# Packing each block's edge inputs into one tile and one load, and merging the two source-row loads, in a two-layer GNN kernel

A Trainium2 kernel in raw Bass, reviewed for correctness before it was run.

## The reference

~~~python
import numpy as np
import jax
import jax.numpy as jnp
def _softmax(x, axis=-1):
    return jax.nn.softmax(x, axis=axis)
def _gelu(x):
    return jax.nn.gelu(x, approximate=True)
def _silu(x):
    return jax.nn.silu(x)
def _sigmoid(x):
    return jax.nn.sigmoid(x)
def _layernorm(x, axis=-1, eps=1e-05):
    m = jnp.mean(x, axis=axis, keepdims=True)
    v = jnp.var(x, axis=axis, keepdims=True)
    return (x - m) / jnp.sqrt(v + eps)
def _scatter_add(tgt, idx, src, axis=0):
    return tgt.at[idx].add(src)
def _segment_sum(src, seg, n):
    return jax.ops.segment_sum(src, seg, n)
kernel_name = 'mk_gnn_resnorm_d2_gnn_r8_18dec5'
def setup_inputs(seed: int=0):
    np.random.seed(seed)
    _w = jnp.asarray
    def _rec_inputs():
        import jax
        import jax.numpy as jnp
        _gk = jax.random.key(seed)
        x = 0.0001712 + 1 * jax.random.normal(jax.random.fold_in(_gk, 1), (12500, 16), jnp.float32)
        src = jax.random.randint(jax.random.fold_in(_gk, 2), (400000,), 0, 12500, jnp.int32)
        dst = jax.random.randint(jax.random.fold_in(_gk, 3), (400000,), 0, 12500, jnp.int32)
        _o = jnp.argsort(dst, stable=True)
        src = src[_o]
        dst = dst[_o]
        edge_attr_16 = 2.32446e-05 + 1 * jax.random.normal(jax.random.fold_in(_gk, 12), (400000, 16), jnp.float32)
        edge_type_8 = jax.random.randint(jax.random.fold_in(_gk, 13), (400000,), 0, 8, jnp.int32)
        return (x, src, dst, edge_attr_16, edge_type_8)
    x, src, dst, edge_attr_16, edge_type_8 = _rec_inputs()
    def _L0_gnn_setup():
        import jax, jax.numpy as jnp
        import numpy as np
        N_NODES = 6250
        N_EDGES = 62500
        IN_F = 16
        OUT_F = 16
        E_DIM = 16
        key = jax.random.key(seed)
        k1, k2, k3, k4, k5 = jax.random.split(key, 5)
        feat = jax.random.normal(k1, (N_NODES, IN_F), dtype=jnp.float32)
        efeat = jax.random.normal(k2, (N_EDGES, E_DIM), dtype=jnp.float32)
        W_e = jax.random.normal(k3, (E_DIM, IN_F * OUT_F), dtype=jnp.float32) * (1.0 / np.sqrt(E_DIM))
        b_e = jnp.zeros((IN_F * OUT_F,), dtype=jnp.float32)
        bias = jnp.zeros((OUT_F,), dtype=jnp.float32)
        src = jax.random.randint(k4, (N_EDGES,), 0, N_NODES, dtype=jnp.int32)
        dst = jax.random.randint(k5, (N_EDGES,), 0, N_NODES, dtype=jnp.int32)
        return {'feat': feat, 'efeat': efeat, 'W_e': W_e, 'b_e': b_e, 'bias': bias, 'src': src, 'dst': dst}
    _L0_gnn_all = _L0_gnn_setup()
    _L0_gnn_in = {k: v for k, v in _L0_gnn_all.items() if k in ('W_e', 'b_e', 'bias')}
    del _L0_gnn_all
    def _L1_gnn_setup():
        import jax, jax.numpy as jnp
        import numpy as np
        N_NODES = 12500
        N_EDGES = 125000
        MSG_DIM = 16
        HID_DIM = 16
        N_EDGE_TYPE = 8
        key = jax.random.key(seed)
        ks = jax.random.split(key, 9)
        features = jax.random.normal(ks[0], (N_NODES, HID_DIM), dtype=jnp.float32)
        edge_src = jax.random.randint(ks[1], (N_EDGES,), 0, N_NODES, dtype=jnp.int32)
        edge_dst = jax.random.randint(ks[2], (N_EDGES,), 0, N_NODES, dtype=jnp.int32)
        edge_type = jax.random.randint(ks[3], (N_EDGES,), 0, N_EDGE_TYPE, dtype=jnp.int32)
        edge_emb = jax.random.normal(ks[4], (N_EDGE_TYPE, MSG_DIM * HID_DIM), dtype=jnp.float32) * 0.1
        s = 1.0 / np.sqrt(HID_DIM)
        w_ih = jax.random.uniform(ks[5], (3 * HID_DIM, MSG_DIM), minval=-s, maxval=s, dtype=jnp.float32)
        w_hh = jax.random.uniform(ks[6], (3 * HID_DIM, HID_DIM), minval=-s, maxval=s, dtype=jnp.float32)
        b_ih = jax.random.uniform(ks[7], (3 * HID_DIM,), minval=-s, maxval=s, dtype=jnp.float32)
        b_hh = jax.random.uniform(ks[8], (3 * HID_DIM,), minval=-s, maxval=s, dtype=jnp.float32)
        return {'features': features, 'edge_src': edge_src, 'edge_dst': edge_dst, 'edge_type': edge_type, 'edge_emb': edge_emb, 'w_ih': w_ih, 'w_hh': w_hh, 'b_ih': b_ih, 'b_hh': b_hh}
    _L1_gnn_all = _L1_gnn_setup()
    _L1_gnn_in = {k: v for k, v in _L1_gnn_all.items() if k in ('edge_emb', 'w_ih', 'w_hh', 'b_ih', 'b_hh')}
    del _L1_gnn_all
    return {'x': x, 'src': src, 'dst': dst, 'edge_attr_16': edge_attr_16, 'edge_type_8': edge_type_8, 'L0_gnn_W_e': _L0_gnn_in['W_e'], 'L0_gnn_b_e': _L0_gnn_in['b_e'], 'L0_gnn_bias': _L0_gnn_in['bias'], 'L1_gnn_edge_emb': _L1_gnn_in['edge_emb'], 'L1_gnn_w_ih': _L1_gnn_in['w_ih'], 'L1_gnn_w_hh': _L1_gnn_in['w_hh'], 'L1_gnn_b_ih': _L1_gnn_in['b_ih'], 'L1_gnn_b_hh': _L1_gnn_in['b_hh']}
def reference(x, src, dst, edge_attr_16, edge_type_8, L0_gnn_W_e, L0_gnn_b_e, L0_gnn_bias, L1_gnn_edge_emb, L1_gnn_w_ih, L1_gnn_w_hh, L1_gnn_b_ih, L1_gnn_b_hh):
    import jax
    import jax.numpy as jnp
    def _L0_gnn_ref(feat, efeat, W_e, b_e, bias, src, dst):
        import jax, jax.numpy as jnp
        import numpy as np
        N_NODES = 6250
        N_EDGES = 62500
        IN_F = 16
        OUT_F = 16
        E_DIM = 16
        E = efeat.shape[0]
        N, in_f = feat.shape
        out_f = bias.shape[0]
        ew = (efeat @ W_e + b_e).reshape(E, in_f, out_f)
        msg = jnp.einsum('ei,eio->eo', feat[src], ew)
        summed = jax.ops.segment_sum(msg, dst, num_segments=N)
        cnt = jax.ops.segment_sum(jnp.ones((E,), feat.dtype), dst, num_segments=N)
        neigh = summed / jnp.maximum(cnt, 1.0)[:, None]
        return neigh + bias
    def _L1_gnn_ref(features, edge_src, edge_dst, edge_type, edge_emb, w_ih, w_hh, b_ih, b_hh):
        import jax, jax.numpy as jnp
        import numpy as np
        N_NODES = 12500
        N_EDGES = 125000
        MSG_DIM = 16
        HID_DIM = 16
        N_EDGE_TYPE = 8
        n_nodes = features.shape[0]
        A = edge_emb[edge_type].reshape(-1, MSG_DIM, HID_DIM)
        h_src = features[edge_src]
        msg = jnp.einsum('emh,eh->em', A, h_src)
        m = jax.ops.segment_sum(msg, edge_dst, num_segments=n_nodes)
        gi = m @ w_ih.T + b_ih
        gh = features @ w_hh.T + b_hh
        i_r, i_z, i_n = jnp.split(gi, 3, axis=-1)
        h_r, h_z, h_n = jnp.split(gh, 3, axis=-1)
        r = jax.nn.sigmoid(i_r + h_r)
        z = jax.nn.sigmoid(i_z + h_z)
        n = jnp.tanh(i_n + r * h_n)
        h_new = (1.0 - z) * n + z * features
        return h_new
    x = _layernorm(x + _L0_gnn_ref(x, edge_attr_16, L0_gnn_W_e, L0_gnn_b_e, L0_gnn_bias, src, dst), axis=-1)
    x = _layernorm(x + _L1_gnn_ref(x, src, dst, edge_type_8, L1_gnn_edge_emb, L1_gnn_w_ih, L1_gnn_w_hh, L1_gnn_b_ih, L1_gnn_b_hh), axis=-1)
    return x
_drawn_inputs = setup_inputs
def setup_inputs(seed=0):
    import zlib
    import numpy as np
    out = dict(_drawn_inputs(seed))
    spreads = {'L0_gnn_b_e': (0.0, 0.1), 'L0_gnn_bias': (0.0, 0.1)}
    factors = {}
    for name, (base, spread) in spreads.items():
        noise = np.random.default_rng([zlib.crc32(name.encode()), seed]).standard_normal(out[name].shape)
        drawn = base * np.exp(spread * noise) if base else spread * noise
        out[name] = jnp.asarray(drawn.astype(out[name].dtype))
    for name, factor in factors.items():
        out[name] = (out[name] * factor).astype(out[name].dtype)
    return out
~~~

## The kernel before

This version passed the check below.

Parts that the change does not touch are left out, as marked.

~~~python
import concourse.bass as bass
from concourse import mybir
P = 128
F = 16
K2 = F * F
ALU = mybir.AluOpType
ACT = mybir.ActivationFunctionType
AX = mybir.AxisListType
F32 = mybir.dt.float32
F32R = mybir.dt.float32r
I32 = mybir.dt.int32
U16 = mybir.dt.uint16
BF16 = mybir.dt.bfloat16
G = 25
START = [0, 8, 15, G]
NS = len(START) - 1
LN_AT = (0, 12, 34, 56, 78, 98)
N_LN = len(LN_AT) - 1
PICKED = [4, 5, 6, 7, 13, 14, 21, 22, 23, 24, 20]
H = ((11, 11), (11, 11))
HM = max(max(h) for h in H)
SCUT = [[[sum(p < START[j] for p in PICKED[:h]) for j in range(NS + 1)] for h in hs] for hs in H]
HCUT = [[(0, 5, h) for h in hs] for hs in H]
NH = 2
RING = 6
TURN = (12, 12)
N_CAND = 4
FILL = (8, 8)
WARM = 10
FIRST_S = (8, 8)
S_AT, T_AT, R_AT = (4, 2), (5, 4), (6, 6)
GATHERED = [[[[g for g in range(START[j], START[j + 1]) if g not in PICKED[:h]] for j in range(NS)] for h in hs] for hs in H]
# ... lines 33 to 35 left out
FIRST_GATHERED = [[[g for g in range(START[j], START[j + 1]) if g not in PICKED[m:h[0]]] for j in range(NS)] for m, h in zip(MADE_0, H)]
FIRST_PAIRS = [(5, 6), (6, 8), (8, 10)] + ([(10, 11)] if H[1][0] == 11 else [])
assert all(c[1] == HALF_1 for c in HCUT[1])
SUMMED = [(0, 4), (4, 6), (6, 10), (10, 11)]
assert all(PICKED[t] == PICKED[a] + t - a for a, b in SUMMED for t in range(a, b))
PAIRS = [[[(t, min(t + 2, h)) for t in range(0, h, 2)] for h in hs] for hs in H]
AFTER_OWN = ([{4: 0, 5: 1, 6: 2, 7: 3, 8: 4, 11: 5, 12: 6}] * 2, [{5: 0, 6: 1, 9: 3, 10: 4, 12: 5}] * 2)
AFTER_SUMS = (10, 7)
AFTER_LAST = ([{0: 7, 1: 8, 2: 9, 3: 10}] * 2, [{0: 7, 1: 8, 2: 9, 4: 10}] * 2)
SUB = 4
GPAD = -(-G // SUB) * SUB
WN = 32
TC, NG = 5, 20
CHUNKS = (0, 1, 4, 2, 3)
PER_ROW = 98
ROW_MUL, ROW_SHIFT = 2675, 17
NG_MUL, NG_SHIFT = 205, 12
NG_LAST = PER_ROW - (TC - 1) * NG
assert 0 < NG_LAST <= NG and NG_LAST % 2 == 0 and CHUNKS[0] != TC - 1 != CHUNKS[-1] and all(n * NG_MUL >> NG_SHIFT == n // NG for n in range(PER_ROW))
BLK = P * G
LOG_WN = 5
ROW = 8
N_WIN = SUB
SUB_OF = [g % SUB for g in range(G)]
SUB_COLS = [SUB_OF.count(s) for s in range(SUB)]
COLUMN = [sum(SUB_COLS[:SUB_OF[g]]) + SUB_OF[:g].count(SUB_OF[g]) for g in range(G)]
FIRST_POS = [min(g for g in range(G) if SUB_OF[g] == s) for s in range(SUB)]
LAST_POS = [max(g for g in range(G) if SUB_OF[g] == s) for s in range(SUB)]
def build(nc, x, src, src_pick, dst, dst_rows_in, ea, etype, W_e, b_e, bias, A_t, w_ihT, w_hhT, b_ih, b_hh, out):
    N, NB = x.shape[0], src.shape[0]
    T = A_t.shape[0] // F
    assert NB % 2 == 1 and NB <= P and T * F == P
    R = P
    C = PER_ROW
    assert C == LN_AT[-1] and C * R >= N
    assert all((b - a - 1) * (F + 1) + P <= 512 for a, b in zip(LN_AT, LN_AT[1:]))
    ZW = K2 + 1 + F
    ZS = ZW + 1
    NPAD = N + P
    assert NPAD >= C * R
    N_MAX = (N - 1) // WN + 1
    AGG1 = 32
    ROWS1 = AGG1 + F
    FULL, LEFT = divmod(N, PER_ROW)
    assert FULL == P - 1 and 0 < LEFT < PER_ROW and (N // 2) * ROW_MUL < 2 ** 24
    assert all((n // 2) * ROW_MUL >> ROW_SHIFT == n // PER_ROW for n in range(N))
    GB = 7
    GC, GW = 4 * F, P
    n_gate = C // (2 * GB)
    N_HT = -(-C // 4)
    HT_OF = [int(g % 5 in (1, 3)) for g in range(N_HT)]
    OUT = ((0, 3), (3, 5), (5, 7))
    EARLY = OUT[1][1]
    assert OUT[-1][1] == n_gate
    SPAN_AT = max(ROW * NB, 2 * GB * P)
    assert SPAN_AT + ROW * NB <= BLK
    assert (GB - 1) * GC + GW <= 512 and n_gate * 2 * GB == C
    PB = 512
    ROW_SHARE = (0, 5, 10, 2 * GB)
    ROWS_AHEAD = 3
    assert ROWS_AHEAD * 2 * GB * P <= G * ZS and 2 * GB * P <= BLK and R == P
    h_dram = nc.dram_tensor("h_rows", [C * R, F], F32, kind="Internal").ap()
    span_dram = nc.dram_tensor("block_span", [NB, ROW], I32, kind="Internal").ap()
    mod_dram = nc.dram_tensor("src_mod_rows", [NB, HM * P], U16, kind="Internal").ap()
    grp_dram = nc.dram_tensor("src_grp", [NB, P * HM], I32, kind="Internal").ap()
    from contextlib import ExitStack
    with ExitStack() as ctx:
        def sb(name, shape, dt=F32):
            return ctx.enter_context(nc.sbuf_tensor(name, shape, dt))[tuple(slice(None) for _ in shape)]
        def ps(name, shape):
            return ctx.enter_context(nc.psum_tensor(name, shape, F32))[tuple(slice(None) for _ in shape)]
        def sem(name):
            return ctx.enter_context(nc.semaphore(name))
# ... lines 109 to 113 left out
        HALF = [max(c[j + 1] - c[j] for cs in HCUT for c in cs) for j in range(NH)]
        pick = [sb(f"pick{j}", [P, TC, HALF[j] * P], F32R) for j in range(NH)]
        dist = [sb(f"dist{j}", [P, max(HALF) * P], BF16) for j in range(TC)]
        chunk_node_i = sb("chunk_node_i", [P, TC], I32)
        chunk_node = sb("chunk_node", [P, TC])
        table_p = [sb(f"table_{n}", [P, PER_ROW * F], F32R) for n in ("hi", "lo")]
        neg_node = sb("neg_node", [P, TC])
        zero = sb("zero", [P, 1])
        grp = [sb(f"grp{b}", [P, HM], I32) for b in range(2)]
        grp_hot = sb("grp_hot", [P, HM, NG])
        cand = sb("cand", [P, N_CAND, F, NG])
        xs = [z[0][b][:, :, K2 + 1:ZW] for b in range(2)], [
            m[:, G * ZS - 2 - G * F:G * ZS - 2].rearrange("p (g f) -> p g f", f=F) for m in z_mem]
        idx = [sb(f"idx{b}", [P, G], I32) for b in range(2)]
        dstb = [sb(f"dstb{b}", [P, GPAD], I32) for b in range(2)]
        eab = [sb(f"eab{b}", [P, G, F]) for b in range(2)]
        typ = [sb(f"typ{b}", [P, G], I32) for b in range(2)]
        table = sb("table", [P, PER_ROW * F])
        dst_mem = sb("dst_mem", [P, BLK])
        dst_rows = dst_mem[0:NB, :].bitcast(I32)
        n_src = HM * P
        h = sb("h", [R, C, F])
        src_rows = h[:].rearrange("r c f -> r (c f)")[0:NB, 0:n_src].bitcast(I32)
        src_q, src_p, src_s, src_c = (z_mem[1][0:NB, n * n_src:(n + 1) * n_src].bitcast(I32) for n in range(4))
        src_out = onehot[1][0:NB, :, :].rearrange("p g w -> p (g w)")[:, 0:n_src // 2].bitcast(U16)
        span = sb("span", [NB, ROW], I32)
        span_hi = sb("span_hi", [NB, SUB], I32)
        span_row = dst_mem[0:1, SPAN_AT:SPAN_AT + ROW * NB].bitcast(I32).rearrange("p (b c) -> p b c", c=ROW)
        lo_i = dst_mem[:, 0:ROW * NB].bitcast(I32).rearrange("p (b c) -> p b c", c=ROW)
        lo_f = sb("lo_f", [P, NB, SUB])
        col_i = sb("col_i", [P, P], I32)
        col_f = sb("col_f", [P, P])
        ident = sb("ident", [P, P])
# ... lines 147 to 210 left out
        s_split = sem("s_split")
        s_first = sem("s_first")
        s_hi = sem("s_hi")
        s_loads = sem("s_loads")
        s_row = [sem(f"s_row_{e}") for e in ("dve", "act", "pool")]
        s_done = sem("s_done")
        L = []
        for k in range(2):
            L.append(dict(
                idx=[sem(f"l{k}_idx{b}") for b in range(2)],
                inp=[sem(f"l{k}_in{b}") for b in range(2)],
                src=[[sem(f"l{k}_src{b}_{j}") for j in range(NH)] for b in range(2)],
                grp=[sem(f"l{k}_grp{b}") for b in range(2)],
                got=[[sem(f"l{k}_got{b}_{u}") for u in range(NS)] for b in range(2)],
                picked=sem(f"l{k}_picked"), pick_act=sem(f"l{k}_pick_act"),
                dist=sem(f"l{k}_dist"),
                cand=sem(f"l{k}_cand"),
                hot_g=sem(f"l{k}_hot_g"), sel=sem(f"l{k}_sel"),
                z=sem(f"l{k}_z"), free=sem(f"l{k}_free"), coef=sem(f"l{k}_coef"), rel=sem(f"l{k}_rel"),
                rel_x=sem(f"l{k}_rel_x"), match_x=sem(f"l{k}_match_x"),
                match=sem(f"l{k}_match"), mm=sem(f"l{k}_mm"), mS=sem(f"l{k}_mS"),
# ... lines 232 to 234 left out
        def gates(g):
            j = g % 2 * 2
            return psN[0:R, j:j + 2, 0:GB * GC].rearrange("r j (c k) -> r j c k", k=GC)
        def ln_cols(g):
            return slice(LN_AT[g], LN_AT[g + 1])
        gate_rows = [z_mem[0][:, n * 2 * GB * P:(n + 1) * 2 * GB * P] for n in range(ROWS_AHEAD)] + [dst_mem[:, 0:2 * GB * P]]
        def rows_of_gate(g, n):
            c0, c1 = ROW_SHARE[n], ROW_SHARE[n + 1]
            to = gate_rows[g % len(gate_rows)][:, c0 * P:c1 * P].rearrange("p (c r) -> p c r", r=P)
            return to, nodeT[:, 0:C * P].rearrange("p (r c) -> p c r", c=C)[:, g * 2 * GB + c0:g * 2 * GB + c1, :]
        def gate_cols(g0, g1):
            return slice(g0 * 2 * GB, g1 * 2 * GB)
        def cols(t, c):
            return t[:, c:c + C * (R - 1) + 1:C]
        def rows_at(t, c0, c1):
            return t[0:2 * F, 0:C * R].rearrange("p (r c) -> p c r", c=C)[:, c0:c1, :]
# ... lines 251 to 281 left out
        def windows_of(eng, b):
            _, (n_win,) = nc.values_load_multi_w_load_instructions(
                span_row[0:1, bass.ds(b, 1), N_WIN:N_WIN + 1].rearrange("p a b -> p (a b)"), [eng.engine], min_val=0,
                max_val=N_MAX, skip_runtime_bounds_check_because="a count, worked out from the destinations")
            return n_win
        def counter(eng, name):
            at = eng.alloc_register(name)
            eng.reg_mov(at, 0)
            return at
        def for_each_window(eng, n_win, extra, body):
            with eng.Fori(1, n_win) as q:
# ... lines 293 to 297 left out
        def _(sp):
            def store_nodes(rows, tile, cs, s):
                p16 = FULL // 16 * 16
                for a, b in ((0, p16), (p16, FULL)):
                    sp.dma_start(rows[a * C:b * C, :].rearrange("(r c) f -> r c f", c=C)[:, cs, :], tile[a:b, cs, :]).then_inc(s, 16)
                if cs.start < LEFT:
                    c1 = min(cs.stop, LEFT)
                    sp.dma_start(rows[FULL * C + cs.start:FULL * C + c1, :].rearrange("(r c) f -> r c f", r=1),
                                 tile[FULL:P, cs.start:c1, :]).then_inc(s, 16)
            def load_idx(k, b, buf):
                sp.dma_start(idx[buf][:], src[bass.ds(b, 1), :].rearrange("a (p g) -> (a p) g", p=P)).then_inc(L[k]["idx"][buf], 16)
            def load(k, b, buf):
                s = L[k]["inp"][buf]
                sp.dma_start(dstb[buf][:], dst[bass.ds(b, 1), :].rearrange("a (p g) -> (a p) g", p=P)).then_inc(s, 16)
                if k == 0:
                    sp.dma_start(eab[buf][:].rearrange("p g f -> p (g f)"),
                                 ea[bass.ds(b, 1), :].rearrange("a (p n) -> (a p) n", p=P)).then_inc(s, 16)
                else:
                    sp.dma_start(typ[buf][:], etype[bass.ds(b, 1), :].rearrange("a (p g) -> (a p) g", p=P)).then_inc(s, 16)
            def load_half(k, b, buf, j):
                at = slice(HCUT[k][buf][j] * P, HCUT[k][buf][j + 1] * P)
                sp.dma_start(src_mod[buf][:, at], mod_dram[bass.ds(b, 1), at].rearrange("a n -> (a n)")
                             .partition_broadcast(P)).then_inc(L[k]["src"][buf][j], 16)
            def load_grp(k, b, buf):
                sp.dma_start(grp[buf][:], grp_dram[bass.ds(b, 1), :]
                             .rearrange("a (p t) -> (a p) t", p=P)).then_inc(L[k]["grp"][buf], 16)
            def load_first():
                at = slice(HALF_1 * P, H[1][0] * P)
                sp.dma_start(src_mod[0][:, at], mod_dram[0:1, at].rearrange("a n -> (a n)").partition_broadcast(P)).then_inc(s_first, 16)
                sp.dma_start(grp[0][:], grp_dram[0:1, :].rearrange("a (p t) -> (a p) t", p=P)).then_inc(s_first, 16)
            def load_src(k, b, buf):
                for j in range(NH):
                    load_half(k, b, buf, j)
                load_grp(k, b, buf)
            def edge_loads(k):
                l = L[k]
                def more(b, buf, r):
                    def half(j):
                        sp.wait_ge(l["pick_act"], TC * (NH * b + j + 1) + 1)
                        sp.sem_inc(s_loads)
                        load_half(k, b + 2, buf, j)
                    half(0)
                    sp.wait_ge(l["hot_g"], b + 1)
                    sp.sem_inc(s_loads)
                    load_grp(k, b + 2, buf)
                    sp.wait_ge(l["rel"], b + 1)
                    sp.wait_ge(l["coef"], b + 1)
                    sp.sem_inc(s_loads)
                    load(k, b + 2, buf)
                    half(1)
                    for j in range(NS):
                        sp.wait_ge(l["got"][buf][j], got_of(k, buf, j, r))
                        sp.sem_inc(s_loads)
                    load_idx(k, b + 2, buf)
                with sp.Fori(0, (NB - 3) // 2) as i:
                    for buf in range(2):
                        more(2 * i + buf, buf, i)
                more(NB - 3, 0, (NB - 3) // 2)
            load_idx(0, 0, 0)
            nb16 = NB // 16 * 16
            sp.dma_start(src_rows[0:nb16, :], src_pick[0:nb16, :]).then_inc(s_sr, 16)
            sp.dma_start(src_rows[nb16:NB, :], src_pick[nb16:NB, :]).then_inc(s_sr, 16)
            sp.dma_start(dst_rows[0:nb16, :], dst_rows_in[0:nb16, :]).then_inc(s_dr, 16)
            sp.dma_start(dst_rows[nb16:NB, :], dst_rows_in[nb16:NB, :]).then_inc(s_dr, 16)
            load(0, 0, 0)
            load_idx(0, 1, 1)
            load(0, 1, 1)
            sp.wait_ge(s_w0z, 1)
            sp.dma_start(W0[:, 0, 0:F], W_e[0:P, :]).then_inc(s_w, 16)
            sp.dma_start(W0[:, 1, 0:F], W_e[P:2 * P, :]).then_inc(s_w, 16)
            sp.dma_start(W0[1:1 + F, 2, 0:F], b_e).then_inc(s_w, 16)
            sp.dma_start(A1[:, AGG1:ROWS1], A_t).then_inc(s_w, 16)
            sp.dma_start(gate_w[0:F, 0:2 * F], w_hhT[:, 0:2 * F]).then_inc(s_w, 16)
            sp.dma_start(gate_w[0:F, 3 * F:GC], w_hhT[:, 2 * F:3 * F]).then_inc(s_w, 16)
            sp.dma_start(gate_w[F:F + 1, 0:3 * F], b_ih).then_inc(s_w, 16)
            sp.dma_start(gate_w[F + 1:F + 2, 0:2 * F], b_hh[:, 0:2 * F]).then_inc(s_w, 16)
            sp.dma_start(gate_w[F + 1:F + 2, 3 * F:GC], b_hh[:, 2 * F:3 * F]).then_inc(s_w, 16)
            sp.dma_start(gate_w[AGG1:ROWS1, 0:3 * F], w_ihT).then_inc(s_w, 16)
            sp.dma_start(bias_b[:], bias[0, :].partition_broadcast(R)).then_inc(s_w, 16)
            sp.wait_ge(s_mod, 1)
            sp.dma_start(mod_dram[0:nb16, :], src_out[0:nb16, :]).then_inc(s_modd, 16)
            sp.dma_start(mod_dram[nb16:NB, :], src_out[nb16:NB, :]).then_inc(s_modd, 16)
            sp.wait_ge(s_modd, 32)
            for j in range(NH):
                load_half(0, 1, 1, j)
            sp.wait_ge(s_grp, 1)
            sp.dma_start(grp_dram[0:nb16, :], src_rows[0:nb16, :]).then_inc(s_grpd, 16)
            sp.dma_start(grp_dram[nb16:NB, :], src_rows[nb16:NB, :]).then_inc(s_grpd, 16)
            sp.wait_ge(s_grpd, 32)
            load_grp(0, 1, 1)
            sp.wait_ge(s_span, 1)
            sp.dma_start(span_dram, span[:]).then_inc(s_spd, 16)
            sp.wait_ge(s_spd, 16)
            sp.dma_start(span_row[:], span_dram.rearrange("(a b) c -> a b c", a=1)).then_inc(s_spr, 16)
            sp.dma_start(lo_i[:], span_dram.partition_broadcast(P)).then_inc(s_spr, 16)
            edge_loads(0)
            sp.wait_ge(L[0]["pick_act"], TC * NH * (NB - 1) + 1)
            sp.wait_ge(L[0]["hot_g"], NB - 1)
            load_src(1, 1, 1)
            sp.wait_ge(L[0]["pick_act"], TC * NH * NB + 1)
            sp.wait_ge(L[0]["hot_g"], NB)
            load_first()
            sp.wait_ge(s_agg[0], 1)
            for b in range(2):
                load_idx(1, b, b)
                load(1, b, b)
            for g in range(N_LN):
                sp.wait_ge(s_h, g + 1)
                sp.dma_start(h_dram.rearrange("(r c) f -> r c f", c=C)[:, ln_cols(g), :], yb[:, ln_cols(g), :]).then_inc(s_hd, 16)
            edge_loads(1)
            for n, qs in enumerate(OUT):
                sp.wait_ge(s_out, n + 1)
                store_nodes(out, yb, gate_cols(*qs), s_done)
            sp.wait_ge(s_done, 16 * (2 * len(OUT) + sum(gate_cols(*qs).start < LEFT for qs in OUT)))
        N_TAB = 48
        N_W = 11 * 16
        @block.gpsimd
        def _(pool):
            def gathers(k, table):
                l = L[k]
                def body(b, buf, r, columns):
                    pool.wait_ge(l["idx"][buf], 16 * (r + 1))
                    pool.wait_ge(l["free"], b + 1)
                    n = 0
                    for j in range(NS):
                        for g in columns[j]:
                            if b > 0:
                                if n in AFTER_OWN[k][buf]:
                                    pool.wait_ge(l["picked"], picked_of(k, buf, r, AFTER_OWN[k][buf][n] + 1))
                                if n in AFTER_LAST[k][buf]:
                                    pool.wait_ge(l["picked"], picked_of(k, 1 - buf, r - 1 + buf, AFTER_LAST[k][buf][n] + 1))
                                if n == AFTER_SUMS[k]:
                                    pool.wait_ge(l["mm"], b)
                            n += 1
                            pool.indirect_dma_start(
                                xs[k][buf][:, g, :], None, table,
                                bass.IndirectOffsetOnAxis(ap=idx[buf][:, g:g + 1], axis=0),
                            ).then_inc(l["got"][buf][j], 16)
                for b in range(NB):
                    body(b, b % 2, b // 2, GATHERED[k][b % 2] if b else FIRST_GATHERED[k])
            pool.iota(col_i[:], [[1, P]], base=0, channel_multiplier=0).then_inc(s_const, 1)
            pool.memset(ident[:], 0.0).then_inc(s_const, 1)
            pool.wait_ge(s_const, 2)
            pool.affine_select(out=ident[:], in_=ident[:], compare_op=ALU.not_equal, fill=1.0, base=0,
                               pattern=[[-1, P]], channel_multiplier=1).then_inc(s_const, 1)
            pool.iota(chunk_node_i[:], [[P, TC]], base=0, channel_multiplier=1).then_inc(s_const, 1)
            gathers(0, x)
            for g in range(N_LN - 1):
                cs = ln_cols(g)
                pool.wait_ge(s_nm, g + 1)
                pool.tensor_tensor(yb[:, cs, :], ya[:, cs, :], h[:, cs, :], ALU.add).then_inc(s_nh, 1)
            for g in range(N_LN):
                cs = ln_cols(g)
                pool.wait_ge(s_h, g + 1)
                pool.tensor_copy(h_pad[:, cs, 0:F], yb[:, cs, :]).then_inc(s_hs, 1)
                pool.tensor_copy(h[:, cs, :], yb[:, cs, :]).then_inc(s_hh, 1)
            pool.wait_ge(s_hd, 16 * N_LN)
            gathers(1, h_dram)
            def copy_rows(g):
                if g >= len(gate_rows):
                    pool.wait_ge(s_g, g - len(gate_rows) + 1)
                pool.tensor_copy(*rows_of_gate(g, 2)).then_inc(s_row[2], 1)
            pool.wait_ge(s_agg[1], 1)
            for g in range(ROWS_AHEAD):
                copy_rows(g)
            for g in range(n_gate):
                cs = gate_cols(g, g + 1)
                pool.wait_ge(s_n, g + 1)
                pool.tensor_tensor(yb[:, cs, :], h[:, cs, :], ya[:, cs, :], ALU.subtract).then_inc(s_pool, 1)
                pool.wait_ge(s_pool, g + 1)
                pool.tensor_tensor(yb[:, cs, :], yb[:, cs, :], rz[:, cs, F:2 * F], ALU.mult).then_inc(s_u, 1)
                if g + ROWS_AHEAD < n_gate:
                    copy_rows(g + ROWS_AHEAD)
        @block.scalar
        def _(act):
            def evacuate(k):
                l = L[k]
                extra = counter(act, f"act_extra{k}")
                def sums_to_rows(tp, tS, w):
                    act.wait_ge(tp, w + 1)
                    if k == 0:
                        act.copy(sumT[:].rearrange("p a b -> p (a b)"), psT).then_inc(tS, 1)
                    else:
                        act.copy(sumT[:, 0, :], psT[:, 0:P]).then_inc(tS, 1)
                def pick_half(b, buf, r, j):
                    n, lo, hi = TC * (NH * b + j), HCUT[k][buf][j] * P, HCUT[k][buf][j + 1] * P
                    def distances():
                        if isinstance(b, int) and b == 0:
                            act.wait_ge(s_first, 32)
                        else:
                            act.wait_ge(l["src"][buf][j], 16 * (r + buf))
                        for i, c in enumerate(CHUNKS):
                            act.wait_ge(l["pick_act"], n + i + 2 - TC)
                            act.activation(dist[i][:, 0:hi - lo], src_mod[buf][:, lo:hi],
                                           ACT.Abs, bias=neg_node[:, c:c + 1]).then_inc(l["dist"], 1)
                    def picks(*turns):
                        for i in turns:
                            if i == 0:
                                act.wait_ge(l["picked"], picked_of(k, 1 - buf, r - 1 + buf, HCUT[k][1 - buf][j + 1]))
                            act.wait_ge(l["dist"], n + i + 1)
                            act.activation(pick[j][:, CHUNKS[i], 0:hi - lo], dist[i][:, 0:hi - lo], ACT.Relu,
                                           bias=1.0, scale=-1.0).then_inc(l["pick_act"], 1)
                    return distances, picks
                def whole_half(b, buf, r, j):
                    distances, picks = pick_half(b, buf, r, j)
                    distances()
                    picks(*range(TC))
                def sums_to_sbuf(mS):
                    W = ZW if k == 0 else P
# ... lines 507 to 582 left out
            def roots(summed, n, cs, done):
                act.wait_ge(summed, n)
                act.activation(st[2][:, cs], st[1][:, cs], ACT.Sqrt, bias=eps[:, 0:1], scale=1.0 / F).then_inc(done, 1)
            for g in range(N_LN):
                if g < N_LN - 1:
# ... lines 588 to 604 left out
            def copy_rows(g):
                if g >= len(gate_rows):
                    act.wait_ge(s_g, g - len(gate_rows) + 1)
                act.copy(*rows_of_gate(g, 1)).then_inc(s_row[1], 1)
            act.wait_ge(s_agg[1], 1)
# ... lines 610 to 626 left out
        def _(pe):
            def sums(k):
                l = L[k]
                extra = counter(pe, f"pe_extra{k}")
                W = ZW if k == 0 else P
                def bank(buf, t):
                    return (TURN[k] * buf + t) % RING
                def pick_rows(b, buf, r, t):
# ... lines 635 to 641 left out
                    for i, c in enumerate(CHUNKS):
                        if at == 0:
                            pe.wait_ge(l["pick_act"], TC * (NH * b + j) + i + 2)
                        rows = psN[:, bank(buf, t), 0:NG * F].rearrange("p (f g) -> p f g", g=NG)
                        for part in range(2):
# ... lines 647 to 749 left out
            for g in range(N_HT):
                pe.wait_ge(s_hs, 1 + max(n for n in range(N_LN) if LN_AT[n] <= min(4 * g + 4, C) - 1))
                if g >= 4:
                    pe.wait_ge(s_hc[HT_OF[g - 4]], HT_OF[:g - 3].count(HT_OF[g - 4]))
                else:
                    pe.wait_ge(s_nm, (N_LN if g == 3 else g + 2))
                for c in range(4 * g, min(4 * g + 4, C)):
                    t = pe.transpose(psN[0:2 * F, (g + 1) % 4, (c - 4 * g) * R:(c - 4 * g + 1) * R],
# ... lines 758 to 775 left out
        def _(dve):
# ... lines 777 to 793 left out
            def aggregate(k):
# ... lines 795 to 799 left out
                def add_run(res, acc, w, s):
                    if s == 0:
                        dve.wait_ge(res, w + 1)
                    dve.wait_ge(acc, SUB * w + s + 1)
                    v = nodeT[p0:p1, bass.ds(dve.snap(at[s], min_val=0, max_val=N - 1), WN)]
                    return dve.tensor_tensor(v, v, psR[p0:p1, s * WN:(s + 1) * WN], ALU.add).then_inc(acc, 1)
                def group_hot(b, buf, r):
                    if isinstance(b, int) and b == 0:
                        dve.wait_ge(s_first, 32)
                    else:
                        dve.wait_ge(l["grp"][buf], 16 * (r + buf))
                    dve.tensor_tensor(grp_hot[:, 0:H[k][buf], :], col_f[:, 0:NG].unsqueeze(1).to_broadcast([P, H[k][buf], NG]),
                                      bc(grp[buf][:, 0:H[k][buf]], NG), ALU.is_equal).then_inc(l["hot_g"], 1)
                def select(b, buf, r, t0, t1):
# ... lines 814 to 818 left out
                    dve.tensor_tensor(
                        cand[:, t0 - g0:t1 - g0], psN[:, a:a + m, 0:NG * F].rearrange("p m (f g) -> p m f g", g=NG),
                        grp_hot[:, t0:t1, :].unsqueeze(2).to_broadcast([P, m, F, NG]), ALU.mult).then_inc(l["cand"], m)
                    if t1 == g1:
                        t0 = max(g0, MADE_0[k]) if isinstance(b, int) and b == 0 else g0
                        dve.wait_ge(l["cand"], cand_of(k, buf, r, t1))
                        dve.tensor_reduce(xs[k][buf][:, PICKED[t0]:PICKED[t1 - 1] + 1, :], cand[:, t0 - g0:t1 - g0],
                                          AX.X, ALU.add).then_inc(l["sel"], t1 - t0)
                def relative(b, buf, r):
                    dve.wait_ge(l["inp"][buf], 32 * (r + 1))
                    dve.tensor_tensor(rel[buf].rearrange("p (m s) -> p m s", s=SUB), dstb[buf][:].rearrange("p (m s) -> p m s", s=SUB),
                                      lo_f[:, bass.ds(b, 1), :].to_broadcast([P, GPAD // SUB, SUB]), ALU.subtract).then_inc(l["rel"], 1)
                def match(buf):
                    return dve.tensor_tensor(onehot[buf][:], col_f[:, 0:WN].unsqueeze(1).to_broadcast([P, G, WN]),
                                             bc(rel[buf][:, 0:G], WN), ALU.is_equal)
                def coefficients(b, buf):
                    dve.wait_ge(l["z"], NS * (b + 1))
                    dve.tensor_copy(coef[0][buf], eab[buf][:]).then_inc(l["coef"], 1)
                def match_block(b, buf, r):
                    relative(b, buf, r)
                    if k == 0:
                        if not (isinstance(b, int) and b == 0):
                            coefficients(b, buf)
                    else:
                        dve.tensor_tensor(coef[1][buf], col_f[:, 0:T].unsqueeze(1).to_broadcast([P, G, T]),
                                          bc(typ[buf], T), ALU.is_equal).then_inc(l["coef"], 1)
                    dve.wait_ge(l["rel"], b + 1)
                    match(buf).then_inc(l["match"], 1)
                def outer(b, buf, r, j):
                    cs, m = slice(START[j], START[j + 1]), START[j + 1] - START[j]
                    dve.wait_ge(l["got"][buf][j], got_of(k, buf, j, r))
                    dve.wait_ge(l["sel"], ahead(k, buf, r) + SCUT[k][buf][j + 1])
# ... lines 851 to 855 left out
                def load_windows(b):
                    _, vals = nc.values_load_multi_w_load_instructions(
                        span_row[0:1, bass.ds(b, 1), 0:N_WIN + 1].rearrange("p a b -> p (a b)"), [dve.engine], min_val=0,
                        max_val=N, skip_runtime_bounds_check_because="nodes and a count, all worked out from the destinations")
                    return vals[0:SUB], vals[N_WIN]
                def rows_of_windows(b, buf, lo, n_win):
                    def window(x, q):
# ... lines 863 to 868 left out
                        for s in range(SUB):
                            dve.reg_mov(at[s], lo[s] + q * WN)
                            add_run(l["res_x"], l["acc_x"], x, s)
                        dve.wait_ge(l["acc_x"], SUB * x + SUB + 1)
                    for s in range(SUB):
                        dve.reg_mov(at[s], lo[s])
                        add_run(l["res"], l["acc"], b, s)
                    with dve.If(n_win > 1):
                        for_each_window(dve, n_win, extra, window)
                def first_body():
                    def selects(*pairs):
                        for n in pairs:
                            select(1, 1, 0, *PAIRS[k][1][n])
                    if k == 0:
                        group_hot(1, 1, 0)
                        dve.wait_ge(l["inp"][0], 32)
                        coefficients(0, 0)
                        outer(0, 0, 0, 0)
                        before_blocks()
                        selects(0)
                        match_block(0, 0, 0)
                        outer(0, 0, 0, 1)
                        selects(1)
                    else:
                        group_hot(0, 0, 0)
                        split_table(1)
# ... lines 895 to 903 left out
                    if k == 0:
                        selects(2, 3)
                        match_block(1, 1, 0)
                        outer(1, 1, 0, 0)
                        selects(*range(4, len(PAIRS[k][1])))
                        outer(1, 1, 0, 1)
                    else:
                        selects(*range(2, len(PAIRS[k][1])))
                        match_block(1, 1, 0)
# ... lines 913 to 1092 left out
            def copy_rows(g):
                if g >= len(gate_rows):
                    dve.wait_ge(s_g, g - len(gate_rows) + 1)
                dve.tensor_copy(*rows_of_gate(g, 0)).then_inc(s_row[0], 1)
            for g in range(ROWS_AHEAD):
# ... lines 1098 to 1111 left out
                    sum_new(g - 2)
                if g >= 1:
                    new_rows(g - 1)
            inverse(1, gate_cols(0, EARLY))
            rows_out(0)
            sum_new(n_gate - 1)
            rows_out(1)
            inverse(2, gate_cols(EARLY, n_gate))
            rows_out(2)
_INS = ["x", "src", "src_pick", "dst", "dst_rows", "edge_attr_16", "edge_type_8", "W_e", "b_e", "bias", "A_t", "w_ihT", "w_hhT", "b_ih", "b_hh"]
def kernel(x, src, dst, edge_attr_16, edge_type_8, L0_gnn_W_e, L0_gnn_b_e, L0_gnn_bias, L1_gnn_edge_emb,
           L1_gnn_w_ih, L1_gnn_w_hh, L1_gnn_b_ih, L1_gnn_b_hh):
    import numpy as np
    import concourse.bacc as bacc
    from concourse.bass_utils import run_bass_kernel_spmd
    n_types = L1_gnn_edge_emb.shape[0]
    def blocks(a, columns):
        a = np.asarray(a)
        a = a.reshape(-1, G, P, *a.shape[1:])[:, columns].swapaxes(1, 2)
        return a.reshape(len(a), -1)
    given = dict(
        x=x, src=blocks(src, COLUMN),
        src_pick=np.asarray(src).reshape(-1, G, P)[:, [COLUMN[g] for g in PICKED]].reshape(-1, HM * P),
        dst=blocks(dst, COLUMN + [COLUMN[-1]] * (GPAD - G)), dst_rows=np.asarray(dst).reshape(-1, BLK), edge_attr_16=blocks(edge_attr_16, COLUMN),
        edge_type_8=blocks(edge_type_8, COLUMN),
        W_e=np.asarray(L0_gnn_W_e).reshape(K2, F), b_e=np.asarray(L0_gnn_b_e).reshape(F, F),
        bias=np.asarray(L0_gnn_bias).reshape(1, F),
        A_t=np.asarray(L1_gnn_edge_emb).reshape(n_types, F, F).transpose(0, 2, 1).reshape(n_types * F, F),
        w_ihT=np.asarray(L1_gnn_w_ih).T, w_hhT=np.asarray(L1_gnn_w_hh).T,
        b_ih=np.asarray(L1_gnn_b_ih).reshape(1, 3 * F), b_hh=np.asarray(L1_gnn_b_hh).reshape(1, 3 * F))
    nc = bacc.Bacc("TRN2", target_bir_lowering=False, num_devices=1)
    arrays, args = {}, []
    for name in _INS:
        a = np.ascontiguousarray(given[name])
        arrays[f"in_{name}"] = a
        args.append(nc.dram_tensor(f"in_{name}", a.shape, mybir.dt.from_np(a.dtype), kind="ExternalInput").ap())
    args.append(nc.dram_tensor("out_0", x.shape, F32, kind="ExternalOutput").ap())
    build(nc, *args)
    r = run_bass_kernel_spmd(nc, [arrays], core_ids=[0])
    return r.results[0]["out_0"]
~~~

## The change

Each block of edges used to arrive through separate transfers for source indices, destinations, and edge features or types. The host now interleaves these per partition into `edges_0` and `edges_1`, so one DMA fills one `edge` tile whose column ranges serve as `idx`, `dstb`, `eab` and `typ`. The two half loads of the source rows become one `load_mod`, released once both halves' distances have been taken. The aim is fewer DMAs, fewer semaphores and less fixed cost per block on the sync queue.

~~~diff
--- before.py
+++ after.py
@@ -60,10 +60,10 @@
 SUB_COLS = [SUB_OF.count(s) for s in range(SUB)]
 COLUMN = [sum(SUB_COLS[:SUB_OF[g]]) + SUB_OF[:g].count(SUB_OF[g]) for g in range(G)]
 FIRST_POS = [min(g for g in range(G) if SUB_OF[g] == s) for s in range(SUB)]
 LAST_POS = [max(g for g in range(G) if SUB_OF[g] == s) for s in range(SUB)]
-def build(nc, x, src, src_pick, dst, dst_rows_in, ea, etype, W_e, b_e, bias, A_t, w_ihT, w_hhT, b_ih, b_hh, out):
-    N, NB = x.shape[0], src.shape[0]
+def build(nc, x, edges_0, edges_1, src_pick, dst_rows_in, W_e, b_e, bias, A_t, w_ihT, w_hhT, b_ih, b_hh, out):
+    N, NB = x.shape[0], src_pick.shape[0]
     T = A_t.shape[0] // F
     assert NB % 2 == 1 and NB <= P and T * F == P
     R = P
     C = PER_ROW
@@ -123,12 +123,14 @@
         grp_hot = sb("grp_hot", [P, HM, NG])
         cand = sb("cand", [P, N_CAND, F, NG])
         xs = [z[0][b][:, :, K2 + 1:ZW] for b in range(2)], [
             m[:, G * ZS - 2 - G * F:G * ZS - 2].rearrange("p (g f) -> p g f", f=F) for m in z_mem]
-        idx = [sb(f"idx{b}", [P, G], I32) for b in range(2)]
-        dstb = [sb(f"dstb{b}", [P, GPAD], I32) for b in range(2)]
-        eab = [sb(f"eab{b}", [P, G, F]) for b in range(2)]
-        typ = [sb(f"typ{b}", [P, G], I32) for b in range(2)]
+        EDGE = (G + GPAD + G * F, G + GPAD + G)
+        edge = [sb(f"edge{b}", [P, max(EDGE)], I32) for b in range(2)]
+        idx = [m[:, 0:G] for m in edge]
+        dstb = [m[:, G:G + GPAD] for m in edge]
+        eab = [m[:, G + GPAD:EDGE[0]].bitcast(F32).rearrange("p (g f) -> p g f", f=F) for m in edge]
+        typ = [m[:, G + GPAD:EDGE[1]] for m in edge]
         table = sb("table", [P, PER_ROW * F])
         dst_mem = sb("dst_mem", [P, BLK])
         dst_rows = dst_mem[0:NB, :].bitcast(I32)
         n_src = HM * P
@@ -216,11 +218,10 @@
         s_done = sem("s_done")
         L = []
         for k in range(2):
             L.append(dict(
-                idx=[sem(f"l{k}_idx{b}") for b in range(2)],
                 inp=[sem(f"l{k}_in{b}") for b in range(2)],
-                src=[[sem(f"l{k}_src{b}_{j}") for j in range(NH)] for b in range(2)],
+                src=[sem(f"l{k}_src{b}") for b in range(2)],
                 grp=[sem(f"l{k}_grp{b}") for b in range(2)],
                 got=[[sem(f"l{k}_got{b}_{u}") for u in range(NS)] for b in range(2)],
                 picked=sem(f"l{k}_picked"), pick_act=sem(f"l{k}_pick_act"),
                 dist=sem(f"l{k}_dist"),
@@ -303,65 +304,51 @@
                 if cs.start < LEFT:
                     c1 = min(cs.stop, LEFT)
                     sp.dma_start(rows[FULL * C + cs.start:FULL * C + c1, :].rearrange("(r c) f -> r c f", r=1),
                                  tile[FULL:P, cs.start:c1, :]).then_inc(s, 16)
-            def load_idx(k, b, buf):
-                sp.dma_start(idx[buf][:], src[bass.ds(b, 1), :].rearrange("a (p g) -> (a p) g", p=P)).then_inc(L[k]["idx"][buf], 16)
             def load(k, b, buf):
-                s = L[k]["inp"][buf]
-                sp.dma_start(dstb[buf][:], dst[bass.ds(b, 1), :].rearrange("a (p g) -> (a p) g", p=P)).then_inc(s, 16)
-                if k == 0:
-                    sp.dma_start(eab[buf][:].rearrange("p g f -> p (g f)"),
-                                 ea[bass.ds(b, 1), :].rearrange("a (p n) -> (a p) n", p=P)).then_inc(s, 16)
-                else:
-                    sp.dma_start(typ[buf][:], etype[bass.ds(b, 1), :].rearrange("a (p g) -> (a p) g", p=P)).then_inc(s, 16)
-            def load_half(k, b, buf, j):
-                at = slice(HCUT[k][buf][j] * P, HCUT[k][buf][j + 1] * P)
+                sp.dma_start(edge[buf][:, 0:EDGE[k]], (edges_0, edges_1)[k][bass.ds(b, 1), :]
+                             .rearrange("a (p n) -> (a p) n", p=P)).then_inc(L[k]["inp"][buf], 16)
+            def load_mod(k, b, buf):
+                at = slice(0, H[k][buf] * P)
                 sp.dma_start(src_mod[buf][:, at], mod_dram[bass.ds(b, 1), at].rearrange("a n -> (a n)")
-                             .partition_broadcast(P)).then_inc(L[k]["src"][buf][j], 16)
+                             .partition_broadcast(P)).then_inc(L[k]["src"][buf], 16)
             def load_grp(k, b, buf):
                 sp.dma_start(grp[buf][:], grp_dram[bass.ds(b, 1), :]
                              .rearrange("a (p t) -> (a p) t", p=P)).then_inc(L[k]["grp"][buf], 16)
             def load_first():
                 at = slice(HALF_1 * P, H[1][0] * P)
                 sp.dma_start(src_mod[0][:, at], mod_dram[0:1, at].rearrange("a n -> (a n)").partition_broadcast(P)).then_inc(s_first, 16)
                 sp.dma_start(grp[0][:], grp_dram[0:1, :].rearrange("a (p t) -> (a p) t", p=P)).then_inc(s_first, 16)
             def load_src(k, b, buf):
-                for j in range(NH):
-                    load_half(k, b, buf, j)
+                load_mod(k, b, buf)
                 load_grp(k, b, buf)
             def edge_loads(k):
                 l = L[k]
                 def more(b, buf, r):
-                    def half(j):
-                        sp.wait_ge(l["pick_act"], TC * (NH * b + j + 1) + 1)
-                        sp.sem_inc(s_loads)
-                        load_half(k, b + 2, buf, j)
-                    half(0)
                     sp.wait_ge(l["hot_g"], b + 1)
                     sp.sem_inc(s_loads)
                     load_grp(k, b + 2, buf)
+                    sp.wait_ge(l["dist"], TC * NH * (b + 1))
+                    sp.sem_inc(s_loads)
+                    load_mod(k, b + 2, buf)
                     sp.wait_ge(l["rel"], b + 1)
                     sp.wait_ge(l["coef"], b + 1)
                     sp.sem_inc(s_loads)
-                    load(k, b + 2, buf)
-                    half(1)
                     for j in range(NS):
                         sp.wait_ge(l["got"][buf][j], got_of(k, buf, j, r))
                         sp.sem_inc(s_loads)
-                    load_idx(k, b + 2, buf)
+                    load(k, b + 2, buf)
                 with sp.Fori(0, (NB - 3) // 2) as i:
                     for buf in range(2):
                         more(2 * i + buf, buf, i)
                 more(NB - 3, 0, (NB - 3) // 2)
-            load_idx(0, 0, 0)
+            load(0, 0, 0)
             nb16 = NB // 16 * 16
             sp.dma_start(src_rows[0:nb16, :], src_pick[0:nb16, :]).then_inc(s_sr, 16)
             sp.dma_start(src_rows[nb16:NB, :], src_pick[nb16:NB, :]).then_inc(s_sr, 16)
             sp.dma_start(dst_rows[0:nb16, :], dst_rows_in[0:nb16, :]).then_inc(s_dr, 16)
             sp.dma_start(dst_rows[nb16:NB, :], dst_rows_in[nb16:NB, :]).then_inc(s_dr, 16)
-            load(0, 0, 0)
-            load_idx(0, 1, 1)
             load(0, 1, 1)
             sp.wait_ge(s_w0z, 1)
             sp.dma_start(W0[:, 0, 0:F], W_e[0:P, :]).then_inc(s_w, 16)
             sp.dma_start(W0[:, 1, 0:F], W_e[P:2 * P, :]).then_inc(s_w, 16)
@@ -377,10 +364,9 @@
             sp.wait_ge(s_mod, 1)
             sp.dma_start(mod_dram[0:nb16, :], src_out[0:nb16, :]).then_inc(s_modd, 16)
             sp.dma_start(mod_dram[nb16:NB, :], src_out[nb16:NB, :]).then_inc(s_modd, 16)
             sp.wait_ge(s_modd, 32)
-            for j in range(NH):
-                load_half(0, 1, 1, j)
+            load_mod(0, 1, 1)
             sp.wait_ge(s_grp, 1)
             sp.dma_start(grp_dram[0:nb16, :], src_rows[0:nb16, :]).then_inc(s_grpd, 16)
             sp.dma_start(grp_dram[nb16:NB, :], src_rows[nb16:NB, :]).then_inc(s_grpd, 16)
             sp.wait_ge(s_grpd, 32)
@@ -398,9 +384,8 @@
             sp.wait_ge(L[0]["hot_g"], NB)
             load_first()
             sp.wait_ge(s_agg[0], 1)
             for b in range(2):
-                load_idx(1, b, b)
                 load(1, b, b)
             for g in range(N_LN):
                 sp.wait_ge(s_h, g + 1)
                 sp.dma_start(h_dram.rearrange("(r c) f -> r c f", c=C)[:, ln_cols(g), :], yb[:, ln_cols(g), :]).then_inc(s_hd, 16)
@@ -415,9 +400,9 @@
         def _(pool):
             def gathers(k, table):
                 l = L[k]
                 def body(b, buf, r, columns):
-                    pool.wait_ge(l["idx"][buf], 16 * (r + 1))
+                    pool.wait_ge(l["inp"][buf], 16 * (r + 1))
                     pool.wait_ge(l["free"], b + 1)
                     n = 0
                     for j in range(NS):
                         for g in columns[j]:
@@ -484,9 +469,9 @@
                     def distances():
                         if isinstance(b, int) and b == 0:
                             act.wait_ge(s_first, 32)
                         else:
-                            act.wait_ge(l["src"][buf][j], 16 * (r + buf))
+                            act.wait_ge(l["src"][buf], 16 * (r + buf))
                         for i, c in enumerate(CHUNKS):
                             act.wait_ge(l["pick_act"], n + i + 2 - TC)
                             act.activation(dist[i][:, 0:hi - lo], src_mod[buf][:, lo:hi],
                                            ACT.Abs, bias=neg_node[:, c:c + 1]).then_inc(l["dist"], 1)
@@ -824,9 +809,9 @@
                         dve.wait_ge(l["cand"], cand_of(k, buf, r, t1))
                         dve.tensor_reduce(xs[k][buf][:, PICKED[t0]:PICKED[t1 - 1] + 1, :], cand[:, t0 - g0:t1 - g0],
                                           AX.X, ALU.add).then_inc(l["sel"], t1 - t0)
                 def relative(b, buf, r):
-                    dve.wait_ge(l["inp"][buf], 32 * (r + 1))
+                    dve.wait_ge(l["inp"][buf], 16 * (r + 1))
                     dve.tensor_tensor(rel[buf].rearrange("p (m s) -> p m s", s=SUB), dstb[buf][:].rearrange("p (m s) -> p m s", s=SUB),
                                       lo_f[:, bass.ds(b, 1), :].to_broadcast([P, GPAD // SUB, SUB]), ALU.subtract).then_inc(l["rel"], 1)
                 def match(buf):
                     return dve.tensor_tensor(onehot[buf][:], col_f[:, 0:WN].unsqueeze(1).to_broadcast([P, G, WN]),
@@ -880,9 +865,9 @@
                         for n in pairs:
                             select(1, 1, 0, *PAIRS[k][1][n])
                     if k == 0:
                         group_hot(1, 1, 0)
-                        dve.wait_ge(l["inp"][0], 32)
+                        dve.wait_ge(l["inp"][0], 16)
                         coefficients(0, 0)
                         outer(0, 0, 0, 0)
                         before_blocks()
                         selects(0)
@@ -1117,9 +1102,9 @@
             sum_new(n_gate - 1)
             rows_out(1)
             inverse(2, gate_cols(EARLY, n_gate))
             rows_out(2)
-_INS = ["x", "src", "src_pick", "dst", "dst_rows", "edge_attr_16", "edge_type_8", "W_e", "b_e", "bias", "A_t", "w_ihT", "w_hhT", "b_ih", "b_hh"]
+_INS = ["x", "edges_0", "edges_1", "src_pick", "dst_rows", "W_e", "b_e", "bias", "A_t", "w_ihT", "w_hhT", "b_ih", "b_hh"]
 def kernel(x, src, dst, edge_attr_16, edge_type_8, L0_gnn_W_e, L0_gnn_b_e, L0_gnn_bias, L1_gnn_edge_emb,
            L1_gnn_w_ih, L1_gnn_w_hh, L1_gnn_b_ih, L1_gnn_b_hh):
     import numpy as np
     import concourse.bacc as bacc
@@ -1127,14 +1112,17 @@
     n_types = L1_gnn_edge_emb.shape[0]
     def blocks(a, columns):
         a = np.asarray(a)
         a = a.reshape(-1, G, P, *a.shape[1:])[:, columns].swapaxes(1, 2)
-        return a.reshape(len(a), -1)
+        return a.reshape(len(a), P, -1)
+    ends = [blocks(src, COLUMN), blocks(dst, COLUMN + [COLUMN[-1]] * (GPAD - G))]
+    n_blocks = len(ends[0])
+    edges_0 = np.concatenate(ends + [np.ascontiguousarray(blocks(edge_attr_16, COLUMN)).view(np.int32)], axis=2).reshape(n_blocks, -1)
+    edges_1 = np.concatenate(ends + [blocks(edge_type_8, COLUMN)], axis=2).reshape(n_blocks, -1)
     given = dict(
-        x=x, src=blocks(src, COLUMN),
+        x=x, edges_0=edges_0, edges_1=edges_1,
         src_pick=np.asarray(src).reshape(-1, G, P)[:, [COLUMN[g] for g in PICKED]].reshape(-1, HM * P),
-        dst=blocks(dst, COLUMN + [COLUMN[-1]] * (GPAD - G)), dst_rows=np.asarray(dst).reshape(-1, BLK), edge_attr_16=blocks(edge_attr_16, COLUMN),
-        edge_type_8=blocks(edge_type_8, COLUMN),
+        dst_rows=np.asarray(dst).reshape(-1, BLK),
         W_e=np.asarray(L0_gnn_W_e).reshape(K2, F), b_e=np.asarray(L0_gnn_b_e).reshape(F, F),
         bias=np.asarray(L0_gnn_bias).reshape(1, F),
         A_t=np.asarray(L1_gnn_edge_emb).reshape(n_types, F, F).transpose(0, 2, 1).reshape(n_types * F, F),
         w_ihT=np.asarray(L1_gnn_w_ih).T, w_hhT=np.asarray(L1_gnn_w_hh).T,
~~~

## The check

The check is the build for the chip, then a run in the instruction-level simulator with its race detector on. The run must end, and the outputs must be finite and agree with the reference within bounds. The ways it can end:

A. it passes
B. a data race: two accesses to the same memory (SBUF, PSUM or DRAM) that nothing orders, a PSUM bank conflict among them
C. a semaphore race: a wait that different increments can meet, or an increment or clear that is not ordered with a wait and can change what the wait sees
D. deadlock or hang: instructions wait on each other for ever, whether the build finds the cycle, the simulator stops, or the run times out
E. NaN or inf turns up in an output or on the way
F. wrong values: finite, but they differ from the reference by more than the check allows
G. a read of memory that was never written or still holds another tile's data, or an access out of bounds
H. the build refuses the kernel: no space, an operand or instruction that the hardware rules do not allow, or a check of the builder such as low-precision accumulation
I. the chip stops the program with an error

## The review, before the run

**Reuse of `edge[buf]`.** One DMA now overwrites everything that block b's readers use.
- `idx` is read by Pool's indirect DMAs, counted in `got`.
- `dstb` is read by `relative`, counted in `rel`.
- `eab` and `typ` are read by the DVE instructions that increment `coef`.
- `load(k, b + 2, buf)` comes after the waits on `rel >= b+1`, `coef >= b+1` and all three `got_of(k, buf, j, r)`, so every visible reader is covered.
- At the layer change, `typ` (columns 53:78) overlays the old `eab`. The layer 1 loads follow `sp.wait_ge(s_agg[0], 1)`, as both the index loads and the type loads did before.

**`inp` counts.** There is one DMA of 16 per block and buffer.
- Buffer 0 takes blocks 0, 2, …, 124, which is 63 loads. Block 124 waits for 16·(62+1) = 1008, which matches.
- Pool, `relative` and the early `coefficients(0, 0)` wait all use 16.
- The next load on the same semaphore is issued only after `got` and `rel`, so both waiters have passed. The DMA page's hazard of two transfers in flight on one semaphore does not arise.

**`src` counts.** The wait is `16 * (r + buf)`.
- Block 1 needs 16, supplied by `load_mod(0, 1, 1)` or `load_src(1, 1, 1)`.
- Block 2 needs 16 and block 124 needs 16·62; the even loads after block 0 number 62.
- Both halves wait on the same value, which the single full-row load meets.

**`dist` as the release of `src_mod`.** This deserves the least trust, because its starting value is set in code not shown.
- `picks` waits for `dist >= n + i + 1` with n = TC·(NH·b + j).
- The next half's distances come only after this half's five picks. The starting offset must therefore be exact: lower would hang the old version, and higher would leave picks unordered.
- After block b the value is then 10·(b+1), exactly the new wait.
- In layer 0, block 0 has no picks, so 10 must already be present, and nothing reads `src_mod[0]`.
- In layer 1, block 0 does only half 1, so the value goes from 5 to 10 after reading what `load_first` brought.
- The increment sits on the activation that reads `src_mod`. Dropping the later `pick_act` wait therefore loses no visible reader.

**Deadlock through the new order on the sync queue.**
- `load_mod(b+2)` now waits for `hot_g(b)` and both halves of `dist(b)`. ACT reaches distances for b+2 only after picks of b+1. Those need block b's PE picks through a six-bank ring, hence DVE selects that follow `group_hot(b)`. No cycle forms.
- Destinations and features for b+2 now also wait for `got(b)`. On DVE, `outer(b, …)` already waits for `got(b)`, and in the order shown in `first_body` it precedes `match_block(b+2)`. Gathers of block b depend on `free`, `picked` and `mm` of blocks no later than b, never on loads for b+2.
- `s_loads` rises 6 times per block instead of 7, and no wait on it is visible.

**Layout.**
- EDGE is (25+28+400, 25+28+25) = (453, 78).
- `blocks` returns (125, 128, n). Concatenating on axis 2 and flattening matches `"a (p n) -> (a p) n"`.
- `edge_attr_16` is contiguous float32 viewed as int32 and bitcast back on chip, so no value is converted.
- The three padding destination columns come from the host, so `relative` reads written memory.
- `load_mod` covers 0:1408, the full width, since every entry of H is 11.

**Space and operands.** Per buffer, 1812 bytes replace 1912. Slicing and same-width bitcasts are already used on `dst_mem`. Index columns were strided before.

**Remaining doubt.** Unshown lines could still name `l["idx"]`, a two-level `src`, a removed argument, or use `eab` as scratch. Nothing visible suggests it.

Numerics are untouched.

Chances: A 92%, B 2.5%, C 1%, D 2%, E 0.3%, F 0.7%, G 0.5%, H 0.9%, I 0.1%.

Forecast: A

## The result

The version passed the check. It also gave the right result on a Trainium2 chip.

## Why

The run settles the outcome: the check passed and the chip gave the right result. What follows is why the visible lines support it.

**The merged tile.** The riskiest step is `load(k, b + 2, buf)`, because one DMA now overwrites three sets of columns.
- `dstb` is released by `sp.wait_ge(l["rel"], b + 1)`.
- `eab` or `typ` is released by `sp.wait_ge(l["coef"], b + 1)`.
- `idx` is released by the loop over `got`, whose three groups cover every gathered column.
- All of these stand before the load in `more`. Had the load stayed above the `got` loop, where the old destination load stood, it could have overwritten indices that an indirect DMA still needed (not run).

**Delay without a cycle.** In the old `more`, `load_idx` was the last statement, behind `rel`, `coef` and `got`. Pool's gathers of b+2 therefore had those conditions already.
- Destinations and features are new behind `got` and behind the distances of half 1 of b. Pool's body for block b waits on its own load, on `free` up to b+1, on `picked` of blocks b and b-1, and on `mm` up to b. Nothing visible there needs a load for b+2. Half 1's distances of b wait on `src` of b and on half 0's picks of b, which wait on `picked` of b-1.
- Source half 0 is new behind `hot_g` of block b and behind the distances of half 1 of b. In the old order half 1 of b+2 already waited for that progress on block b and for more.

**Counts on `inp`.** A load adds 16. Buffer 0 serves 63 blocks, so block 124 (r = 62) waits for 1008, and 63 loads give 1008. `relative` and the early feature copy were changed to the 16 scale, and Pool, which already counted by 16, was moved to `inp`. Had `relative` kept `32 * (r + 1)`, block 0 would have waited for 32 with 16 supplied. The load that adds the next 16 stands behind `rel >= 1`, which in the lines shown only the stopped `relative` raises, so both would have stopped (not run). The next load is issued only after both waiters have passed, so one transfer is in flight per semaphore.

**Counts on `src`.** One load covers both halves, and both halves wait for `16 * (r + buf)`. Block 1 needs 16. In buffer 0, block 124 needs 992, which is 62 loads, since block 0 is not counted.

**`dist` as release.** The increment sits on the Abs activation that reads `src_mod`, so it marks the end of that read.
- A half starts at n = TC·(NH·b + j), and its pick i waits for `dist >= n + i + 1`.
- The next half's first distance waits on `pick_act` for this half's first pick, and the two halves together bring the count to 10·(b + 1).
- That equals the new wait `TC * NH * (b + 1)`. A wait five lower would have let `load_mod` overwrite half 1 while ACT still read it (not run).

**Layout.** `blocks` now keeps the partition axis, and `axis=2` joins 25, 28 and 400 or 25 columns per partition. The device view `"a (p n) -> (a p) n"` with `EDGE` = (453, 78) reads exactly that. Joining after flattening would have mixed partitions (not run). Features travel as bits through `.view(np.int32)` and `bitcast(F32)`; a cast would have lost the fractions.

**What is not settled.** The starting values of `dist` and `hot_g` are not printed. They are inferred from waits that worked in the version before, as is what precedes `s_agg[0]`, which guards `typ` over the old `eab`. No timing is shown, so whether fewer loads pay for the later release is open.

## On a chip

The Trainium skill's page "DMA: Bandwidth & Descriptors" says that two transfers in flight on one semaphore can fill a count early. The code keeps one load in flight on each `inp` and `src` semaphore, and the chip run reported here was right.

## The review in hindsight

The forecast was right. The deciding step was listing the readers of `edge[buf]` one by one and finding the counter that releases each, with the load placed after all of them. Checking that the `dist` increment sits on the instruction that reads `src_mod` closed the second risk.

The deadlock argument is weaker than it could be. In part it rests on `outer(b, …)` coming before `match_block(b+2)` "in the order shown in `first_body`", but `first_body` prints only blocks 0 and 1, so the order for b+2 was assumed. A firmer line was in the old code: `load_idx(k, b + 2, buf)` already stood last in `more`, behind `rel`, `coef` and `got`. Pool's gathers of b+2 had those conditions before the change. Only the destination and feature loads and source half 0 were truly delayed, and only those needed a new argument.

## What to carry to other kernels

When several loads become one, the merged load needs the release conditions of every part, so list each reader of each column range and find the counter that proves it finished. Then rescale every wait on the merged semaphore, the special first-block ones included. For deadlock, compare the old and new statement order and argue about the parts whose load now comes later, those queued behind a moved or added wait included.
